# A change to a kernel

A Trainium2 kernel in Tile. Each change is traced through the code before it is run; then its result is given, and at the end why.

## The inputs

From the reference program:

~~~python
kernel_name = 'mk_pixart_seq_d1_seqx_r4_5fe24f'
~~~

The reference program's inputs, by name, type and shape:

~~~text
x: float32 [16, 256, 256]
cond_1024: float32 [16, 256]
ctx_1024: float32 [16, 256, 256]
L0_xcond_W_mod: float32 [256, 1536]
L0_xcond_b_mod: float32 [1536]
L0_xcond_W_qkv: float32 [256, 768]
L0_xcond_b_qkv: float32 [768]
L0_xcond_W_proj: float32 [256, 256]
L0_xcond_b_proj: float32 [256]
L0_xcond_W_qc: float32 [256, 256]
L0_xcond_b_qc: float32 [256]
L0_xcond_W_kvc: float32 [256, 512]
L0_xcond_b_kvc: float32 [512]
L0_xcond_W_cproj: float32 [256, 256]
L0_xcond_b_cproj: float32 [256]
L0_xcond_W_mlp1: float32 [256, 1024]
L0_xcond_b_mlp1: float32 [1024]
L0_xcond_W_mlp2: float32 [1024, 256]
L0_xcond_b_mlp2: float32 [256]
~~~

## The kernel

This version passes the check below. Parts that the changes do not touch are left out, as marked.

~~~python
from collections import defaultdict
from itertools import islice, zip_longest
from contextlib import ExitStack
import concourse.bass as bass
import concourse.tile as tile
from concourse import mybir
from concourse.masks import make_identity
from concourse._compat import with_exitstack
F32 = mybir.dt.float32
F32R = mybir.dt.float32r
AF = mybir.ActivationFunctionType
ALU = mybir.AluOpType
AX = mybir.AxisListType
P = 128
EPS = 1e-6
@with_exitstack
def pixart_block(
    ctx: ExitStack,
    tc: tile.TileContext,
    x, cond, ctxt,
    W_mod, b_mod, W_qkv, W_proj, b_proj, W_qc, W_kvc,
    W_cproj, b_cproj, W_mlp1, W_mlp2, b_mlp2, bias_rows,
    out,
):
    nc = tc.nc
    B, N, H = x.shape
    NH = 16
    HD = H // NH
    SCALE = HD ** -0.5
    NT = N // P
    KC = H // P
    MLP = W_mlp1.shape[1]
    NF = MLP // P
    class InOrder:
        def __init__(self, eng, on):
            self.eng, self.on = eng, on
        def __getattr__(self, op):
            f = getattr(self.eng, op)
            def issue(*a, **k):
                i = f(*a, **k)
                return tc.keep_in_program_order(i) if self.on else i
            return issue
    E_ = {'M': ((-17, -12, -10, -1, 1), (0, 3, 4, 7, 9), (8, 11, 13, 15)), 'LN': {'s': 'pool', 'c': 'pool', 'q': 'pool'}, 'ON': (1, 1, 1), 'H': (7, 11, 14, 15), 'AP': 23, 'DV': (0, 1), 'HP': (1, 0), 'W1P': [(-9, 1), (-8, 1), (-7, 1), (-6, 1), (-5, 1), (-5, 5), (-4, 1), (-4, 3), (-4, 5), (-3, 1), (-3, 3), (-3, 5), (-2, 1)], 'W2P': [(-4, 7), (-3, 0), (-3, 4), (-3, 6), (-3, 7), (-2, 2), (-2, 4), (-2, 6), (-1, 0), (-1, 1)], 'PRE': 'z0qp z0kp load rest ld2 one0 silu b12 brow L0a turn L0b b4 L0d scale T0t sc1 hik lok T0h T0l b4 shift b4 hiq L1a L1b bk loq K0a K0b K0x K0yp L1d T1t K0l T1h K0s Q0a Q0m bq Q0h Q0x Q0yp T1l Q0l Q0s z1kp z1qp K1a K1b hiv lov Q1a Q1b K1x K1y K1l K1s Q1x Q1y Q1l Q1s L2a L2b L2c V0a V0b bv b5 ld3', 'SL': {(-1, 0): 'V1a', (-1, 1): 'T2t T2h T2p vone z2kp z2qp', (-1, 2): 'V1b', (-1, 3): 'rest', (-1,4): 'M0 rest one1 ld4', (-1, 5): 'K2a L3a', (-1, 6): 'K2m L3b L3p L3c', (-1, 7): 'd3 one2 rest', (0, 0): 'd6 rest', (0, 1): 'rest', (0, 2): 'd3', (0, 4): 'rest', (1, 0): 'rest', (1, 2): 'rest', (1, 4): 'rest', (30, 0): 'd3', (30, 1): 'd2', (30, 2): 'd3', (30, 5): 'd3', (31, 1): 'd2'}}
    PE = InOrder(nc.tensor, True)
    ACT, DVE, POOL, SP = (InOrder(e, True) for e in (nc.scalar, nc.vector, nc.gpsimd, nc.sync))
    const = ctx.enter_context(tc.tile_pool(name="const", bufs=1))
    work = ctx.enter_context(tc.tile_pool(name="work", bufs=2))
    dram = ctx.enter_context(tc.tile_pool(name="dram", bufs=2, space=bass.MemoryType.DRAM))
    psum = ctx.enter_context(tc.tile_pool(name="psum", bufs=2, space=bass.MemoryType.PSUM))
    LONG, SHORT = "gen", "tr"
    ps_turn = [0]
    def ps_gen(name, tag=None):
        if tag is None and ps_turn[0] is not None:
            ps_turn[0] ^= 1
            tag = (SHORT, LONG)[ps_turn[0]]
        tag = tag or SHORT
        return psum.tile([P, 512], F32, tag=tag, name=name, bufs=2)
    wz = const.tile([P, P], F32, name="wz")
    DVE.memset(wz, 0.0)
    ident = const.tile([P, P], F32, name="ident")
    make_identity(nc, ident)
    mhalf = const.tile([P, 2], F32, name="mhalf")
    POOL.memset(mhalf, -0.5)
    big = [const.tile([P, 2, 8, N], F32R, name=f"big{i}") for i in range(3)]
    vts = [const.tile([P, NT, NH, 32], F32, name=f"v{i}") for i in range(3)]
    wself = const.tile([P, 16, H], F32R, name="wself")
    ones = const.tile([8, N], F32, name="ones")
    DVE.memset(ones, 1.0)
    BMOD, BQKV, BQC, BKVC, BM1 = 0, 12, 18, 20, 24
    ct_ = work.tile([B, 2, H], F32, tag="qkh", name="c_sb", bufs=3)
    c_sb, th = ct_[:, 0], ct_[:, 1]
    SP.dma_start(c_sb, cond)
    X = {}
    def tok(ap, b):
        return ap[b].rearrange("(t p) h -> p t h", p=P)
    def load_x(b):
        X[b] = work.tile([P, NT, H], F32, tag="x", name=f"x_{b}", bufs=5)
        SP.dma_start(X[b], tok(x, b))
    brow = const.tile([32, P], F32, name="brow")
    def stage(w_ap, c0, name, tag="pt", bufs=5, t=None, q=SP):
        if t is None:
            t = work.tile([P, KC, H], F32, tag=tag, name=name, bufs=bufs)
        q.dma_start(t, w_ap[:, c0:c0 + H].rearrange("(k p) c -> p k c", p=P))
        return t
    def apart(w):
        return w.rearrange("p k (q c) -> p k c q", c=KC)
    def chunks_of(w):
        return w.rearrange("p k (c q) -> p k c q", c=KC)
    def split(hi, lo, src, eng=POOL, hp=0):
        (DVE, POOL, ACT)[E_['HP'][hp]].tensor_copy(hi, src) if E_['HP'][hp] < 2 else ACT.copy(hi, src)
        eng.tensor_tensor(lo, src, hi, ALU.subtract)
    def stage_rows(t, w_ap):
        for i in range(4):
            r = i % 2 * P + i // 2 * 64
            SP.dma_start(t[32 * i:32 * i + 32], w_ap[r:r + 64].rearrange("(g q) c -> q g c", q=32))
    def wtile(name, c):
        return [const.tile([P, KC, c], F32R, name=f"{name}{s}") for s in ("h", "l")]
# ... lines 98 to 100 left out
    cpT = const.tile([P, 12, B], F32, name="cpT")
    bqkv = const.tile([P, 6, B], F32, name="bqkv")
    sc1 = const.tile([P, 2, 2, B], F32, name="sc1")
    bT = const.tile([P, 32], F32, name="bT")
    bP = const.tile([P, 2, 2, KC], F32, name="bP")
    sT = const.tile([P, KC, B], F32, name="sT")
    cb = const.tile([P, H], F32, name="cb")
    gd = dram.tile([B, 4, H], F32, name="gd", bufs=1)
    cd = dram.tile([1, H], F32, name="cd", bufs=1)
    st = psum.tile([P, 2, 512], F32, tag="st", name="st", bufs=1)
    sp = psum.tile([P, 2, 512], F32, tag="s", name="s", bufs=1)
    spots = []
    def cols(dst, src, rhs, bias, name, stack=False):
        pst = st[:, len(spots) % 2, 2 * B * len(spots):]
        spots.append(name)
        n = 0
        for w in src:
            for t in range(w.shape[2] // P):
                for k in range(KC):
                    PE.matmul(pst[:, n * B:(n + 1) * B], w[:, k, t::2] if stack else w[:, k, t * P:(t + 1) * P], rhs[:, k],
                              start=(k == 0), stop=(k == KC - 1))
                n += 1
        DVE.tensor_tensor(dst, pst[:, :n * B].rearrange("p (n b) -> p n b", b=B),
                          bias.unsqueeze(2).to_broadcast([P, n, B]), ALU.add)
    def cols_wide(dst, w, lhs, bias, name):
        row = work.tile([B, H], F32, tag="xg", name=f"row_{name}")
        pst = ps_gen(f"ps_{name}")
        for k in range(KC):
            PE.matmul(pst[:B, :H], lhs[:, k], w[:, k], start=(k == 0), stop=(k == KC - 1))
        ACT.copy(row, pst[:B, :H])
        yield
        pst = ps_gen(f"psc_{name}")
        for n in range(KC):
            PE.transpose(pst[:, n * B:(n + 1) * B], row[:, n * P:(n + 1) * P], ident[:B, :B])
        DVE.tensor_tensor(dst, pst[:, :KC * B].rearrange("p (n b) -> p n b", b=B),
                          bias.unsqueeze(2).to_broadcast([P, KC, B]), ALU.add)
    def busy(n, where):
        for _ in range(n):
            PE.matmul(where[:, :P], wz, wz, start=True, stop=True)
    ts = [work.tile([P, 2, KC, H], F32, tag="pt", name=f"wf{i}", bufs=5) for i in range(3)]
    wm0, wm1, wk, wq, wv = (ts[i // 2][:, i % 2] for i in range(5))
    dummy = const.tile([P, 2], F32, name="dummy")
    def f_load():
        X[0] = work.tile([P, NT, H], F32, tag="x", name="x_0", bufs=5)
        ACT.dma_start(X[0], tok(x, 0))
        for i, r in enumerate((BQKV, BQC)):
            ACT.dma_start(bP[:, i], bias_rows[r:r + 4].rearrange("(s r) (q c) -> (r q) s c", r=2, c=KC))
        stage(W_mod, H, "", t=wm1)
        SP.dma_start(brow, bias_rows)
        stage(W_qkv, H, "", t=wk)
        stage(W_mod, 0, "", t=wm0)
        stage(W_qkv, 0, "", t=wq)
        load_x(1)
        stage(W_qkv, 2 * H, "", t=wv)
    def f_silu():
        ACT.activation(dummy, mhalf, AF.Tanh)
        ACT.activation(th, c_sb, AF.Tanh, scale=0.5)
        DVE.scalar_tensor_tensor(th, th, 1.0, c_sb, ALU.add, ALU.mult)
    def f_turn():
        pst = st[:, 1, 480:]
        for k in range(KC):
            PE.transpose(pst[:, k * B:(k + 1) * B], th[:, k * P:(k + 1) * P], ident[:B, :B])
        ACT.mul(sT.rearrange("p k b -> p (k b)"), pst[:, :KC * B], 0.5)
    def f_brow():
        pst = sp[:, 1, :32]
        PE.transpose(pst[:, :32], brow, ident[:32, :32])
        ACT.copy(bT, pst[:, :32])
    def f_scale():
        cols(cpT[:, 2:4], [wm1], sT, bT[:, BMOD + 2:BMOD + 4], "scale")
    def f_sc1():
        DVE.tensor_scalar(sc1[:, 0], cpT[:, 2:4], 1.0, None, ALU.add)
    def f_shift():
        cols(cpT[:, 0:2], [wm0], sT, bT[:, BMOD:BMOD + 2], "shift")
    def f_b(i):
        w = (wq, wk, wv)[i]
        cols(bqkv[:, 2 * i:2 * i + 2], [w], cpT, bP[:, 0, i] if i < 2 else bT[:, BQKV + 4:BQKV + 6],
             "b" + "qkv"[i], i < 2)
    def f_hi(i):
        src, dst = (wq, wk, wv)[i], (Wq, Wk, Wv)[i][0]
        if i < 2:
            src, dst = apart(src), chunks_of(dst)
        ACT.copy(dst, src)
    def f_lo(i):
        w = (Wq, Wk, Wv)[i]
        if i < 2:
            POOL.tensor_tensor(chunks_of(w[1]), apart((wq, wk)[i]), chunks_of(w[0]), ALU.subtract)
        else:
            DVE.tensor_tensor(w[1], wv, w[0], ALU.subtract)
    def setup_rest():
        gb = work.tile([B, 2, 2, H], F32, tag="pt", name="gb", bufs=5)
        gA, bb = gb[:, 0], gb[:, 1]
        bc = const.tile([1, H], F32, name="bc")
# ... lines 193 to 218 left out
        stage_rows(wcp, W_cproj)
        wkc, wqc = stage(W_kvc, 0, "wkc_f", "g", 3), stage(W_qc, 0, "wqc_f", "c", 2)
        wvc = stage(W_kvc, H, "wvc_f", "x1", 6)
        yield
        split(Wp[0], Wp[1], wp)
# ... lines 224 to 233 left out
    def layernorm(src, name):
        o = Box()
        def stats():
            o.st = work.tile([P, NT, 6], F32, tag="bnst", bufs=4, name=f"st_{name}")
            for t in range(NT):
                DVE.bn_stats(o.st[:, t], src()[:, t])
        def rstd(power=True):
            o.mv = work.tile([P, NT, 2], F32, tag="bnmv", bufs=4, name=f"mv_{name}")
            for t in range(NT):
                DVE.bn_aggr(o.mv[:, t], o.st[:, t])
            o.rs = work.tile([P, NT], F32, tag="rstd", bufs=4, name=f"rs_{name}")
            DVE.tensor_scalar(o.rs, o.mv[:, :, 1], EPS, None, ALU.add)
            if power:
                o.pow()
        def pow():
            POOL.tensor_tensor(o.rs, o.rs, mhalf, ALU.pow)
        def apply(eng=E_['LN'].get(name[0])):
            o.xn = work.tile([P, NT, H], F32, tag="xn", name=f"xn_{name}", bufs=3)
            if eng == "act":
                nb = work.tile([P, NT], F32, tag="nb", name=f"nb_{name}")
                DVE.scalar_tensor_tensor(nb, o.mv[:, :, 0], -1.0, o.rs, ALU.mult, ALU.mult)
            for t in range(NT):
                if eng == "act":
                    ACT.activation(o.xn[:, t], src()[:, t], AF.Identity, bias=nb[:, t:t + 1],
                                   scale=o.rs[:, t:t + 1])
                else:
                    (DVE if eng == "dve" else POOL).tensor_scalar(
                        o.xn[:, t], src()[:, t], o.mv[:, t, 0:1], o.rs[:, t:t + 1],
                        ALU.subtract, ALU.mult)
        o.steps, o.pow = [stats, rstd, apply], pow
        return o
    def transposed(src, name, scale=None, pool=False):
        o = Box()
        def turn():
            o.ps = ps_gen(f"psT_{name}", SHORT)
            for f in range(KC):
                for t in range(NT):
                    PE.transpose(o.ps[:, f * N + t * P:f * N + (t + 1) * P],
                                 src()[:, t, f * P:(f + 1) * P], ident)
        def high():
            hi = work.tile([P, KC, N], F32R, tag="xTh", name=f"xTh_{name}", bufs=4)
            lo = work.tile([P, KC, N], F32R, tag="xTl", name=f"xTl_{name}", bufs=4)
            o.xT = (hi, lo)
            if scale is None:
                ACT.copy(hi.rearrange("p k n -> p (k n)"), o.ps)
            else:
                for f in range(KC):
                    ACT.activation(hi[:, f], o.ps[:, f * N:(f + 1) * N], AF.Identity, scale=scale[f])
        def low():
            hi, lo = o.xT
            if scale is None:
                DVE.tensor_tensor(lo.rearrange("p k n -> p (k n)"), o.ps,
                                  hi.rearrange("p k n -> p (k n)"), ALU.subtract)
            else:
                for f in range(KC):
                    DVE.scalar_tensor_tensor(lo[:, f], o.ps[:, f * N:(f + 1) * N], scale[f],
                                             hi[:, f], ALU.mult, ALU.subtract)
        def full():
            o.y = work.tile([P, KC, N], F32, tag="y", name=f"y_{name}", bufs=1)
            if scale is None:
                ACT.copy(o.y.rearrange("p k n -> p (k n)"), o.ps)
            else:
                for f in range(KC):
                    ACT.activation(o.y[:, f], o.ps[:, f * N:(f + 1) * N], AF.Identity, scale=scale[f])
        def rest_pool():
            hi, lo = o.xT
            POOL.tensor_tensor(lo, o.y, hi, ALU.subtract)
        def low_pool():
            full()
            rest_pool()
        o.full, o.rest_pool = full, rest_pool
        o.parts = [turn, high, low]
        o.low_pool = low_pool
        o.turn, o.high, o.low = turn, high, low_pool if pool else low
        return o
    def mm3(dst, W, f, xT):
        n = 0
        for k in range(KC):
            for a, b in ((W[0], xT[0]), (W[0], xT[1]), (W[1], xT[0])):
                PE.matmul(dst, a[:, k, f * P:(f + 1) * P], b[:, k],
                          start=(n == 0), stop=(n == 3 * KC - 1))
                n += 1
    def mm3_tok(dst, xT, t, W, kn=KC, start=True, stop=True):
        n = 0
        for k in range(kn):
            for a, b in ((xT[0], W[0]), (xT[0], W[1]), (xT[1], W[0])):
                PE.matmul(dst, a[:, k, t * P:(t + 1) * P], b[:, k],
                          start=(start and n == 0), stop=(stop and n == 3 * kn - 1))
                n += 1
    def lane(o, half):
        rows = slice(half * 64, half * 64 + 64)
        for low in (False, True):
# ... lines 326 to 339 left out
    def lanes(x, y):
        if x:
            x.ps, x.fresh = ps_gen(f"ps_{x.name}", LONG), True
        return zip_longest(*(lane(o, half) for half, o in enumerate((x, y)) if o))
    def run(steps, n=12):
        for _ in islice(steps, n):
            pass
    def to_stack(W, src, bias, dst, which, name):
        o = Box()
        lo_row = (2, 1)[which]
        o.W, o.src, o.tok, o.name = W, src, False, name
        def first():
            o.ps = ps_gen(f"ps_{name}", LONG)
            mm3(o.ps[:, 0:N], W, 0, src.xT)
        def third():
            mm3(o.ps[:, N:], W, 1, src.xT)
        def second():
            third()
            high()
        def high():
            o.hi = work.tile([P, KC, N], F32R, tag="qkh", name=f"h_{name}", bufs=3)
            for f in range(KC):
                ACT.activation(o.hi[:, f], o.ps[:, f * N:(f + 1) * N], AF.Identity, bias=bias[f])
        def low():
            o.lo = work.tile([P, KC, N], F32R, tag="qkl", name=f"l_{name}", bufs=3)
            for f in range(KC):
                DVE.scalar_tensor_tensor(o.lo[:, f], o.ps[:, f * N:(f + 1) * N], bias[f], o.hi[:, f],
                                         ALU.add, ALU.subtract)
        def low_pool():
            o.lo = work.tile([P, KC, N], F32R, tag="qkl", name=f"l_{name}", bufs=3)
            y = work.tile([P, KC, N], F32, tag="y", name=f"y_{name}", bufs=1)
            for f in range(KC):
                ACT.activation(y[:, f], o.ps[:, f * N:(f + 1) * N], AF.Identity, bias=bias[f])
            POOL.tensor_tensor(o.lo, y, o.hi, ALU.subtract)
        def send(part, q=SP):
            row = (0, 3 - lo_row, lo_row)[part]
            q.dma_start(dst[row:row + 4 * 31 + 1:4].bitcast(F32), (o.hi if part < 2 else o.lo).bitcast(F32))
# ... lines 377 to 380 left out
        o.high, o.low = high, low
        o.send_high = lambda: [send(part) for part in range(2)]
        o.send_low = lambda: send(2)
        o.steps = [first, second]
        return o
    def to_v(W, src, vt, name):
        o = Box()
        o.W, o.src, o.tok, o.name = W, src, True, f"v_{name}"
        def first():
            o.ps = ps_gen(f"psv_{name}", SHORT)
            mm3_tok(o.ps[:, 0:H], src.xT, 0, W)
        def second():
            mm3_tok(o.ps[:, H:], src.xT, 1, W)
            keep()
        def keep():
            ACT.copy(vt[:, :, :, 0:2 * HD:2], o.ps.rearrange("p (t h i) -> p t h i", t=NT, h=NH))
        o.steps = [first, second]
# ... lines 398 to 400 left out
    G = {}
    X2d = dram.tile([B, N, H], F32, name="x2d", bufs=1)
    def load(u):
        if u.kind == "s":
            load_x(u.b)
        else:
            u.ct = work.tile([P, NT, H], F32, tag="c", name=f"c_{u.b}")
            SP.dma_start(u.ct, tok(ctxt, u.b))
    def bc_t(ap):
        return ap.unsqueeze(1).to_broadcast([P, NT, H])
    def build_pre(u):
        b = u.b
        u.mx = None
        if u.kind == "s":
            ln = layernorm(lambda: X[b], f"s{b}")
            u.ln = [ln]
            T = transposed(lambda: ln.xn, f"s{b}", [sc1[:, 0, f, b:b + 1] for f in range(KC)])
# ... lines 418 to 421 left out
        else:
            lc = layernorm(lambda: u.ct, f"c{b}")
            lx = layernorm(lambda: X1[b], f"q{b}")
            u.ln = [lc, lx]
            Tc = transposed(lambda: lc.xn, f"c{b}", pool=True)
            Tx = transposed(lambda: lx.xn, f"q{b}", pool=True)
            u.T = [Tc, Tx]
            u.K = to_stack(Wkc, Tc, [bP[:, 1, 1, f:f + 1] for f in range(KC)], u.k, 1, f"kc{b}")
            u.Q = to_stack(Wqc, Tx, [bP[:, 1, 0, f:f + 1] for f in range(KC)], u.q, 0, f"qc{b}")
            u.V = to_v(Wvc, Tc, u.v, f"c{b}")
    def build_post(u):
        b, name = u.b, f"{u.kind}{u.b}"
        W = Wp if u.kind == "s" else Wcp
        o = Box()
        def begin():
            if u.kind == "c":
                return
            G[b] = work.tile([P, 2, H], F32, tag="g", name=f"g_{b}", bufs=3)
            SP.dma_start(G[b].rearrange("p a h -> p (a h)"),
                         gd[b, 0:2].rearrange("a h -> (a h)").partition_broadcast(P))
        def gate():
            if u.kind == "c":
                return
            o.xg = work.tile([P, NT, H], F32, tag="xg", name=f"xg_{b}")
            POOL.tensor_tensor(o.xg, X[b], bc_t(G[b][:, 1]), ALU.add)
        def pull(G):
            if G == 0:
                o.U = work.tile([P, KC, N], F32, tag="U", name=f"U_{name}")
                o.S = work.tile([64, 64], F32, tag="S", name=f"S_{name}")
            SP.dma_start(o.S[32 * G:32 * G + 32], u.oT[1:98:32, G])
            SP.dma_start(o.U[64 * G:64 * G + 64], u.oT[0:P - 1:2, G])
        def recip():
            DVE.reciprocal(o.S, o.S)
        def spread():
            o.rd = dram.tile([2, 4, 2 * N], F32, tag="rd", name=f"rd_{name}")
            SP.dma_start(o.rd, o.S)
        def back():
            o.R = work.tile([P, KC, N], F32, tag="R", name=f"R_{name}", bufs=1)
            SP.dma_start(o.R, o.rd.rearrange("g h n -> (g h) n").unsqueeze(1).to_broadcast([8, HD, 2 * N]))
        def norm():
            POOL.tensor_tensor(o.U, o.U, o.R, ALU.mult)
        aT = Box()
        def high():
            aT.xT = [work.tile([P, KC, N], F32R, tag=f"xT{c}", name=f"xT{c}_a{name}", bufs=4) for c in "hl"]
            DVE.tensor_copy(aT.xT[0], o.U)
        def low():
            POOL.tensor_tensor(aT.xT[1], o.U, aT.xT[0], ALU.subtract)
        def proj(t, tag=LONG):
            if t == 0:
                o.ps = ps_gen(f"psP_{name}", tag)
            mm3_tok(o.ps[:, t * H:(t + 1) * H], aT.xT, t, W)
        def end():
            t1 = work.tile([P, NT, H], F32, tag="t1", name=f"t1_{name}")
            o.t1 = t1
            ACT.copy(t1.rearrange("p t h -> p (t h)"), o.ps)
        def add():
            t1 = o.t1
            if u.kind == "s":
                POOL.tensor_tensor(t1, t1, bc_t(G[b][:, 0]), ALU.mult)
                X1[b] = work.tile([P, NT, H], F32, tag="x1", name=f"x1_{b}", bufs=6)
                POOL.tensor_tensor(X1[b], o.xg, t1, ALU.add)
            else:
                POOL.tensor_tensor(t1, t1, X1[b], ALU.add)
                o.out = t1
        def store():
            if u.kind == "c":
                SP.dma_start(tok(X2d, b), o.out)
        o.W, o.src, o.tok, o.name = W, aT, True, f"P_{name}"
        o.begin, o.gate, o.proj, o.end, o.add, o.store = begin, gate, proj, end, add, store
        o.pull, o.recip, o.spread, o.back, o.norm, o.high, o.low = pull, recip, spread, back, norm, high, low
        u.post = o
    def heads(g):
        return [(par, 2 * g + j) for j in range(2) for par in range(2)]
    turn_of_s = [0]
    def s_tile(u, g, par, t, bank=None, home=sp):
# ... lines 497 to 507 left out
        if u.mx is None:
            u.mx = work.tile([P, 2, 2, 4, NT], F32, tag="mx", name=f"mx_{u.n}", bufs=3)
# ... lines 510 to 519 left out
    def m_part(u, hf):
        pst = ps_gen(f"psm_{u.n}_{hf}", SHORT)
        PE.transpose(pst[:16, :P], u.mx[:, hf].rearrange("p r a t -> p (r a t)"), ident)
        m = work.tile([16, P], F32R, tag="m", name=f"m_{u.n}_{hf}", bufs=1)
        ACT.mul(m, pst[:16, :P], -1.0)
        SP.dma_start(u.q[63:P:64, 4 * hf:4 * hf + 4, :].bitcast(F32), m.bitcast(F32))
    def t_part(u, pair, par):
        for c in range(NT):
            PE.matmul(st[:, par, c * N:(c + 1) * N],
                      u.k[par * 64:par * 64 + 64, pair, c * P:(c + 1) * P],
                      u.q[par * 64:par * 64 + 64, pair, :], start=True, stop=True)
            if c == 0:
                yield
        yield
    def exp(u, pair):
        u.pt[pair] = work.tile([P, 2, NT, N], F32, tag="pt", name=f"pt_{u.n}_{pair}", bufs=5)
        ACT.activation(u.pt[pair].rearrange("p r c n -> p (r c n)"), st.rearrange("p r n -> p (r n)"),
                       AF.Exp, scale=SCALE)
    later = []
    def exps():
        for f in later:
            f()
        later.clear()
    def in_turn(*pieces):
        for _ in range(2):
            for f in pieces:
                next(f)
    def av_part(u, g):
        if g % 2 == 0:
            u.po = ps_gen(f"o_{u.n}_{g}", SHORT).rearrange("p (g n) -> p g n", g=2)
        for c in range(NT):
            for h in range(4):
                par, pair = h // 2, 2 * g + h % 2
                PE.matmul(u.po[h * 32:(h + 1) * 32, g % 2], u.v[:, c, par * 8 + pair], u.pt[pair][:, par, c],
                          start=(c == 0), stop=(c == NT - 1), tile_position=(0, h * 32))
        if g % 2 == 1:
            if g == 1:
                u.oT = work.tile([P, 2, 2, N], F32, tag="oT", name=f"oT_{u.n}", bufs=1)
            ACT.copy(u.oT[:, g // 2].rearrange("p g n -> p (g n)"), u.po.rearrange("p g n -> p (g n)"))
    AHEAD = 5
    seq = [("s", b) for b in range(AHEAD)]
    for b in range(B):
        if b + AHEAD < B:
            seq.append(("s", b + AHEAD))
        seq.append(("c", b))
    units = []
    for n, (kind, b) in enumerate(seq):
        u = Box()
        u.n, u.kind, u.b = n, kind, b
        u.qk, u.v = big[n % 3], vts[n % 3]
        u.q, u.k = u.qk[:, 0], u.qk[:, 1]
        u.pt = {}
        units.append(u)
    nu = len(units)
    M = {}
    def mlp_load(b):
        m = M[b] = Box()
        m.h, m.hT = {}, {}
        m.xt = work.tile([P, NT, H], F32, tag="x", name=f"x2_{b}", bufs=5)
        SP.dma_start(m.xt, tok(X2d, b))
        m.ln = layernorm(lambda: m.xt, f"m{b}")
    def mlp_bias(b):
        POOL.tensor_tensor(M[b].xt, M[b].xt, bc_t(cb), ALU.add)
    def mlp_stats(b):
        M[b].ln.steps[0]()
        M[b].ln.steps[1]()
    def mlp_apply(b):
        M[b].ln.steps[2]("dve")
    def mlp_residual(b):
        m = M[b]
        m.g = work.tile([P, 2, H], F32, tag="g", name=f"gm_{b}", bufs=3)
        SP.dma_start(m.g.rearrange("p a h -> p (a h)"),
                     gd[b, 2:4].rearrange("a h -> (a h)").partition_broadcast(P))
        m.xg = work.tile([P, NT, H], F32, tag="xg", name=f"xmg_{b}")
        DVE.tensor_tensor(m.xg, m.xt, bc_t(m.g[:, 1]), ALU.add)
    def mlp_T(b):
        m = M[b]
        pst = ps_gen(f"psT_m{b}", SHORT)
        for f in range(KC):
            for t in range(NT):
                PE.transpose(pst[:, f * N + t * P:f * N + (t + 1) * P],
                             m.ln.xn[:, t, f * P:(f + 1) * P], ident)
        y = work.tile([P, KC, N], F32, tag="y", name=f"xTf_m{b}", bufs=1)
        hi, lo = (Wkc, Wqc)[b % 2]
# ... lines 604 to 613 left out
        m.xT = (hi, lo)
    NCH = NF // 2
    def mlp_first(b, c, park=None):
        ph = ps_gen(f"ph_{b}_{c}", LONG).rearrange("p (j n) -> p j n", j=2)
        for j in range(2):
            mm3(ph[:, j], W1, 2 * c + j, M[b].xT)
        if park is not None:
            kept = work.tile([P, 2, N], F32, tag=park[0], name=f"hk_{b}_{c}", bufs=park[1])
            for j in range(2):
                f = BM1 + 2 * c + j
                DVE.tensor_scalar(kept[:, j], ph[:, j], bT[:, f:f + 1], None, ALU.add)
            ph = kept
        M[b].h[c] = ph
    def mlp_gelu(b, c):
        ph = M[b].h.pop(c)
        hf = work.tile([P, 2, N], F32, tag="pt", name=f"hf_{b}_{c}", bufs=5)
        hh = work.tile([P, 2, N], F32R, tag="qkh", name=f"hh_{b}_{c}", bufs=3)
        hl = work.tile([P, 2, N], F32R, tag="qkl", name=f"hl_{b}_{c}", bufs=3)
        for dst in (hf, hh):
# ... lines 633 to 635 left out
            for j in range(2):
                f = BM1 + 2 * c + j
                ACT.activation(dst[:, j], ph[:, j], AF.Gelu_apprx_tanh, bias=bT[:, f:f + 1])
        POOL.tensor_tensor(hl, hf, hh, ALU.subtract)
        M[b].hT[c] = (hh, hl)
    def mlp_second(b, c):
        m = M[b]
        hT = m.hT.pop(c)
        if c == 0:
            m.po = [(sp, st)[b % 2][:, t, :H] for t in range(NT)]
        for t in range(NT):
            mm3_tok(m.po[t], hT, t, [W2[0][:, 2 * c:2 * c + 2], W2[1][:, 2 * c:2 * c + 2]],
                    kn=2, start=(c == 0), stop=(c == NCH - 1))
        if c == NCH - 1:
            t1 = work.tile([P, NT, H], F32, tag="t1", name=f"mt_{b}")
            for t in range(NT):
                DVE.tensor_tensor(t1[:, t], m.po[t], m.g[:, 0], ALU.mult)
            y = work.tile([P, NT, H], F32, tag="x1", name=f"y_{b}", bufs=6)
            DVE.tensor_tensor(y, m.xg, t1, ALU.add)
            SP.dma_start(tok(out, b), y)
    W1P, W2P = E_['W1P'], E_['W2P']
    W1 = [wself[:, 8 * i:8 * i + 8].rearrange("p (k c) h -> p k (c h)", k=KC) for i in range(2)]
    W2 = [big[2][:, 0], big[2][:, 1]]
    def mlp_w1():
        wf = []
        SP.dma_start(cb, cd[0].partition_broadcast(P))
        for j in range(4):
            wf.append(stage(W_mlp1, j * H, f"w1_{j}", "x"))
            yield
        wm = []
        for c in (3, 4):
            wm.append(stage(W_mod, c * H, f"wmod{c}", "g", 3))
            yield
        parts = (cols_wide(cpT[:, 6 + k:8 + k], wm[k // 2], sT, bT[:, BMOD + 6 + k:BMOD + 8 + k], f"cpm{k}")
                 for k in (0, 2))
        mod = (x for p in parts for x in (p, p))
        def cut(j):
            c = slice(j * H, (j + 1) * H)
            split(W1[0][:, :, c], W1[1][:, :, c], wf[j], hp=1)
        m = next(mod)
        next(m)
# ... lines 677 to 689 left out
        yield
        next(m, None)
        DVE.tensor_scalar(sc1[:, 1], cpT[:, 8:10], 1.0, None, ALU.add)
    def mlp_w2():
        wf = []
        for j in range(4):
            wf.append(work.tile([P, 2, H], F32, tag="x", name=f"w2_{j}", bufs=5))
            SP.dma_start(wf[j], W_mlp2[j * H:(j + 1) * H].rearrange("(k p) c -> p k c", p=P))
            yield
        wgm = stage(W_mod, 5 * H, "wgm", "g", 3)
        gB, bb = [work.tile([B, 2, H], F32, tag="c", name=n) for n in ("gB", "bb2")]
        SP.dma_start(bb[:, 0], b_mod[5 * H:6 * H].partition_broadcast(B))
        SP.dma_start(bb[:, 1], b_mlp2.partition_broadcast(B))
        for j, t in enumerate(wf):
            yield
            split(W2[0][:, 2 * j:2 * j + 2], W2[1][:, 2 * j:2 * j + 2], t, hp=1)
        yield
        pst = ps_gen("ps_gm")
        for k in range(KC):
            PE.matmul(pst[:B, :H], sT[:, k], wgm[:, k], start=(k == 0), stop=(k == KC - 1))
        DVE.tensor_tensor(gB[:, 0], pst[:B, :H], bb[:, 0], ALU.add)
        DVE.tensor_tensor(gB[:, 1], bb[:, 1], gB[:, 0], ALU.mult)
        SP.dma_start(gd[:, 2:4], gB)
    for u in units:
        build_pre(u)
        build_post(u)
    at = defaultdict(list)
    w1, w2, rest = mlp_w1(), mlp_w2(), setup_rest()
    u0, u1 = units[:2]
    def one_rows(i):
        for par in range(2):
            SP.dma_start(big[i][par * 64 + 63:par * 64 + 64, 1].bitcast(F32), ones)
    u2 = units[2]
    word = {}
# ... lines 724 to 778 left out
    ACT.on, POOL.on, SP.on = E_['ON']
    at_end = defaultdict(list)
    def end(p, f, *a):
        at_end[p // 16 - 1, p % 16].append(lambda: f(*a))
# ... lines 783 to 787 left out
    def unit(n):
        return units[n] if 0 <= n < nu else None
    def visit(n, k, home=sp):
        v, e = unit(n + 1), k
        s = []
        if v:
            s = [s_tile(v, e // 2, par, e % 2, par, home) for par in range(2)]
        if n < 0:
            in_turn(*s)
            return
        t = [t_part(units[n], k, par) for par in range(2)]
        in_turn(*s)
        in_turn(*t)
        later.append(lambda: exp(units[n], k))
    def beat(n, k):
        if n < 0:
            visit(n, k, (st, sp)[k % 2])
            return
        cur, prev, nxt = unit(n), unit(n - 1), unit(n + 1)
        q2, q3, q4 = (v if v and v.n >= m else None
                      for v, m in zip(map(unit, (n + 2, n + 3, n + 4)), (1, 2, 3)))
        p1, p2, p3 = (v and v.post for v in map(unit, (n - 1, n - 2, n - 3)))
        alone = n > nu - 3
        lc = q4 if q4 and q4.kind == "c" else None
        ls = q4 if q4 and q4.kind == "s" else None
        lx = q3 if q3 and q3.kind == "c" else None
        late = lx and lx.b in (0, B - 1)
        early = lc if lc and lc.b not in (0, B - 1) else None
        if k == 0 and q2:
            q2.K.high()
            q2.K.send_high()
        if k == 2 and q2 and n:
            q2.V.keep()
        if k == 4 and q2:
            q2.Q.high()
            q2.Q.send_high()
        if k == 6:
            if q2 and not n:
                q2.V.keep()
            if p2 and not alone:
                p2.end()
        visit(n, k)
        if k == 0:
            if cur:
                m_part(cur, 1)
            exps()
            if prev:
                av_part(prev, 3)
            if q3:
                q3.T[0].turn()
            if q2:
                q2.K.low()
                q2.K.send_low()
            if p3:
                p3.add()
            if p2:
                p2.norm()
            if ls and n > 0:
                load(ls)
        elif k == 1:
            exps()
            run(lanes(q2 and q2.Q, q2 and n and q2.V))
            if prev:
                p1.pull(1)
            if q3:
                q3.T[0].high()
            if p2:
                p2.high()
                p2.low()
            if lc:
                lc.ln[0].steps[0]()
                lc.ln[0].steps[1]()
                lc.ln[0].steps[2]()
        elif k == 2:
            exps()
            if cur:
                av_part(cur, 0)
            if q3 and q3.kind == "s":
                q3.T[0].low()
            elif q3:
                q3.T[0].full()
                q3.T[0].rest_pool()
            if late:
                for f in lx.ln[1].steps:
                    f()
            if p1:
                p1.gate()
        elif k == 3:
            exps()
            if alone and p2:
                p2.proj(0)
                p2.proj(1)
            elif n:
                run(lanes(p2, q2 and q2.Q))
            else:
                run(lanes(q2.V, q2.Q))
            if prev:
                p1.recip()
                p1.spread()
        elif k == 4:
            if nxt:
                m_part(nxt, 0)
            exps()
            if alone:
                p2.end()
            if cur:
                av_part(cur, 1)
            if lx:
                lx.T[1].turn()
            if q2:
                q2.Q.low()
                q2.Q.send_low()
            if p3:
                p3.store()
            if ls and not late:
                ls.ln[0].steps[0]()
                ls.ln[0].steps[1](False)
        elif k == 5:
            exps()
            run(lanes(q3 and q3.K, (None if alone else p2) if n else q2.V))
            if cur:
                cur.post.pull(0)
            if prev:
                p1.back()
            if lx:
                lx.T[1].high()
            if ls and late:
                for f in ls.ln[0].steps:
                    f()
            elif ls:
                ls.ln[0].pow()
                ls.ln[0].steps[2]()
            if early:
                early.ln[1].steps[0]()
            v = unit(n + 5)
            if v and v.kind == "c":
                load(v)
        elif k == 6:
            exps()
            if cur:
                cur.post.begin()
                av_part(cur, 2)
            if lx:
                lx.T[1].full()
                lx.T[1].rest_pool()
            if early:
                early.ln[1].steps[1]()
                early.ln[1].steps[2]()
        elif k == 7:
            exps()
            run(lanes(q3 and q3.V, q3 and q3.K))
            if n == nu - 1:
                p2.add()
                p2.store()
    ps_turn[0] = None
    for n in range(-1, nu):
        ACT.on = E_['ON'][0] or n >= nu - 1
        for k in range(8):
            beat(n, k)
            for f in at[n, k]:
                f()
            if (n - nu, k) in W1P:
                next(w1, None)
            if (n - nu, k) in W2P:
                next(w2, None)
            for q in (2 * k, 2 * k + 1):
# ... lines 954 to 956 left out
    av_part(last, 3)
    o, o1 = last.post, units[-2].post
    pst = iter([lambda: o.pull(1), lambda: (o1.norm(), o1.high(), o1.low()),
                lambda: (o.recip(), o.spread()), lambda: o1.proj(0, SHORT), lambda: o1.proj(1),
                lambda: (o1.end(), o1.add(), o1.store(), o.back()), lambda: None,
                lambda: (o.norm(), o.high(), o.low()), lambda: None,
                lambda: o.proj(0, SHORT), lambda: o.proj(1), lambda: (o.end(), o.add(), o.store())])
    chunks = [(b, c) for b in range(B) for c in range(NCH)]
    mlp_first(*chunks[4])
# ... lines 966 to 970 left out
        ACT.on = i < E_['AP']
# ... lines 972 to 990 left out
_P = 'L0_xcond_'
_INS = ['x', 'cond_1024', 'ctx_1024'] + [_P + n for n in (
    'W_mod', 'b_mod', 'W_qkv', 'W_proj', 'b_proj', 'W_qc', 'W_kvc',
    'W_cproj', 'b_cproj', 'W_mlp1', 'W_mlp2', 'b_mlp2')] + ['bias_rows']
_OUTS = [((16, 256, 256), 'float32')]
def _layout(inputs):
    import numpy as _np
    def heads_inner(a):
        s = a.shape
        return a.reshape(s[:-1] + (s[-1] // 128, 8, 16)).swapaxes(-1, -2).reshape(s)
# ... lines 1001 to 1008 left out
def kernel(**inputs):
# ... lines 1010 to 1016 left out
    for name, a in _layout(inputs).items():
        arrays[f"in_{name}_dram"] = a
        args.append(nc.dram_tensor(f"in_{name}_dram", a.shape, _mybir.dt.from_np(a.dtype), kind="ExternalInput").ap())
    for i, (shape, dtype) in enumerate(_OUTS):
        dt = _mybir.dt.from_np(_np.dtype(dtype))
        args.append(nc.dram_tensor(f"out_{i}_dram", shape, dt, kind="ExternalOutput").ap())
# ... lines 1023 to 1027 left out
~~~

## The check

Each version is built for the chip and then run in the instruction-level simulator with its race detector on. The run must end, and the outputs must be finite and agree with the reference within bounds. A version can fail by a data race, a semaphore race, a deadlock, NaN or inf, wrong values, a read of memory that it has not written, or a refusal by the build. The simulator fills memory that was never written with NaN and refuses most reads of bytes that still belong to an earlier tile. Tile gives a tile its slot at its first write; tiles of one tag take their slots in the order in which the code first writes them, while other ready work may be reordered; a deadlock over slots is found when the kernel is built.

## Change 1, to the kernel above

~~~diff
--- before.py
+++ after.py
@@ -40,7 +40,7 @@
                 i = f(*a, **k)
                 return tc.keep_in_program_order(i) if self.on else i
             return issue
-    E_ = {'M': ((-17, -12, -10, -1, 1), (0, 3, 4, 7, 9), (8, 11, 13, 15)), 'LN': {'s': 'pool', 'c': 'pool', 'q': 'pool'}, 'ON': (1, 1, 1), 'H': (7, 11, 14, 15), 'AP': 23, 'DV': (0, 1), 'HP': (1, 0), 'W1P': [(-9, 1), (-8, 1), (-7, 1), (-6, 1), (-5, 1), (-5, 5), (-4, 1), (-4, 3), (-4, 5), (-3, 1), (-3, 3), (-3, 5), (-2, 1)], 'W2P': [(-4, 7), (-3, 0), (-3, 4), (-3, 6), (-3, 7), (-2, 2), (-2, 4), (-2, 6), (-1, 0), (-1, 1)], 'PRE': 'z0qp z0kp load rest ld2 one0 silu b12 brow L0a turn L0b b4 L0d scale T0t sc1 hik lok T0h T0l b4 shift b4 hiq L1a L1b bk loq K0a K0b K0x K0yp L1d T1t K0l T1h K0s Q0a Q0m bq Q0h Q0x Q0yp T1l Q0l Q0s z1kp z1qp K1a K1b hiv lov Q1a Q1b K1x K1y K1l K1s Q1x Q1y Q1l Q1s L2a L2b L2c V0a V0b bv b5 ld3', 'SL': {(-1, 0): 'V1a', (-1, 1): 'T2t T2h T2p vone z2kp z2qp', (-1, 2): 'V1b', (-1, 3): 'rest', (-1,4): 'M0 rest one1 ld4', (-1, 5): 'K2a L3a', (-1, 6): 'K2m L3b L3p L3c', (-1, 7): 'd3 one2 rest', (0, 0): 'd6 rest', (0, 1): 'rest', (0, 2): 'd3', (0, 4): 'rest', (1, 0): 'rest', (1, 2): 'rest', (1, 4): 'rest', (30, 0): 'd3', (30, 1): 'd2', (30, 2): 'd3', (30, 5): 'd3', (31, 1): 'd2'}}
+    E_ = {'M': ((-17, -12, -10, -1, 1), (0, 3, 4, 7, 9), (8, 11, 13, 15)), 'LN': {'s': 'pool', 'c': 'pool', 'q': 'pool'}, 'ON': (1, 1, 1), 'H': (7, 11, 14, 15), 'AP': 23, 'DV': (0, 1), 'HP': (1, 0), 'W1P': [(-9, 1), (-8, 1), (-7, 1), (-6, 1), (-5, 1), (-5, 5), (-4, 1), (-4, 3), (-4, 5), (-3, 1), (-3, 3), (-3, 5), (-2, 1)], 'W2P': [(-4, 7), (-3, 0), (-3, 4), (-3, 6), (-3, 7), (-2, 2), (-2, 4), (-2, 6), (-1, 0), (-1, 1)], 'PRE': 'z0qp z0kp load rest ld2 one0 silu b12 brow L0a turn L0b b4 L0d scale T0t sc1 hik lok T0h T0l b4 shift b4 hiq L1a L1b bk loq K0a K0b K0x K0yp L1d T1t K0l T1h K0s Q0a Q0m bq Q0h Q0x Q0yp T1l Q0l Q0s z1kp z1qp K1a K1b hiv lov Q1a Q1b K1x K1y K1l K1s Q1x Q1y Q1l Q1s L2a L2b L2c V0a V0b bv b5 ld3', 'SL': {(-1, 0): 'V1a', (-1, 1): 'T2t T2h T2p vone z2kp z2qp', (-1, 2): 'V1b', (-1, 3): 'rest', (-1,4): 'M0 rest one1 ld4', (-1, 5): 'K2a L3a', (-1, 6): 'K2m L3b L3p L3c', (-1, 7): 'd3 one2 rest', (0, 0): 'd6 rest', (0, 1): 'rest', (0, 4): 'rest', (1, 0): 'rest', (1, 2): 'rest', (1, 4): 'rest', (30, 0): 'd3', (30, 1): 'd2', (30, 2): 'd3', (30, 5): 'd3', (31, 1): 'd2'}}
     PE = InOrder(nc.tensor, True)
     ACT, DVE, POOL, SP = (InOrder(e, True) for e in (nc.scalar, nc.vector, nc.gpsimd, nc.sync))
     const = ctx.enter_context(tc.tile_pool(name="const", bufs=1))
@@ -74,7 +74,7 @@
     def tok(ap, b):
         return ap[b].rearrange("(t p) h -> p t h", p=P)
     def load_x(b):
-        X[b] = work.tile([P, NT, H], F32, tag="x", name=f"x_{b}", bufs=5)
+        X[b] = work.tile([P, NT, H], F32, tag="x", name=f"x_{b}", bufs=6)
         SP.dma_start(X[b], tok(x, b))
     brow = const.tile([32, P], F32, name="brow")
     def stage(w_ap, c0, name, tag="pt", bufs=5, t=None, q=SP):
@@ -141,7 +141,7 @@
     wm0, wm1, wk, wq, wv = (ts[i // 2][:, i % 2] for i in range(5))
     dummy = const.tile([P, 2], F32, name="dummy")
     def f_load():
-        X[0] = work.tile([P, NT, H], F32, tag="x", name="x_0", bufs=5)
+        X[0] = work.tile([P, NT, H], F32, tag="x", name="x_0", bufs=6)
         ACT.dma_start(X[0], tok(x, 0))
         for i, r in enumerate((BQKV, BQC)):
             ACT.dma_start(bP[:, i], bias_rows[r:r + 4].rearrange("(s r) (q c) -> (r q) s c", r=2, c=KC))
@@ -242,10 +242,10 @@
             for t in range(NT):
                 DVE.bn_aggr(o.mv[:, t], o.st[:, t])
             o.rs = work.tile([P, NT], F32, tag="rstd", bufs=4, name=f"rs_{name}")
-            DVE.tensor_scalar(o.rs, o.mv[:, :, 1], EPS, None, ALU.add)
             if power:
                 o.pow()
         def pow():
+            POOL.tensor_scalar(o.rs, o.mv[:, :, 1], EPS, None, ALU.add)
             POOL.tensor_tensor(o.rs, o.rs, mhalf, ALU.pow)
         def apply(eng=E_['LN'].get(name[0])):
             o.xn = work.tile([P, NT, H], F32, tag="xn", name=f"xn_{name}", bufs=3)
@@ -260,7 +260,11 @@
                     (DVE if eng == "dve" else POOL).tensor_scalar(
                         o.xn[:, t], src()[:, t], o.mv[:, t, 0:1], o.rs[:, t:t + 1],
                         ALU.subtract, ALU.mult)
-        o.steps, o.pow = [stats, rstd, apply], pow
+        def stat(t):
+            if t == 0:
+                o.st = work.tile([P, NT, 6], F32, tag="bnst", bufs=4, name=f"st_{name}")
+            DVE.bn_stats(o.st[:, t], src()[:, t])
+        o.steps, o.pow, o.stat = [stats, rstd, apply], pow, stat
         return o
     def transposed(src, name, scale=None, pool=False):
         o = Box()
@@ -447,8 +451,8 @@
         def pull(G):
             if G == 0:
                 o.U = work.tile([P, KC, N], F32, tag="U", name=f"U_{name}")
-                o.S = work.tile([64, 64], F32, tag="S", name=f"S_{name}")
-            SP.dma_start(o.S[32 * G:32 * G + 32], u.oT[1:98:32, G])
+                o.S = work.tile([P, 32], F32, tag="S", name=f"S_{name}")
+            SP.dma_start(o.S[64 * G:64 * G + 64], u.oT[1:98:32, G])
             SP.dma_start(o.U[64 * G:64 * G + 64], u.oT[0:P - 1:2, G])
         def recip():
             DVE.reciprocal(o.S, o.S)
@@ -463,7 +467,7 @@
         aT = Box()
         def high():
             aT.xT = [work.tile([P, KC, N], F32R, tag=f"xT{c}", name=f"xT{c}_a{name}", bufs=4) for c in "hl"]
-            DVE.tensor_copy(aT.xT[0], o.U)
+            POOL.tensor_copy(aT.xT[0], o.U)
         def low():
             POOL.tensor_tensor(aT.xT[1], o.U, aT.xT[0], ALU.subtract)
         def proj(t, tag=LONG):
@@ -552,10 +556,13 @@
                 par, pair = h // 2, 2 * g + h % 2
                 PE.matmul(u.po[h * 32:(h + 1) * 32, g % 2], u.v[:, c, par * 8 + pair], u.pt[pair][:, par, c],
                           start=(c == 0), stop=(c == NT - 1), tile_position=(0, h * 32))
-        if g % 2 == 1:
-            if g == 1:
+        if g == 3:
+            o_out(u, 1)
+    def o_out(u, half):
+        if True:
+            if half == 0:
                 u.oT = work.tile([P, 2, 2, N], F32, tag="oT", name=f"oT_{u.n}", bufs=1)
-            ACT.copy(u.oT[:, g // 2].rearrange("p g n -> p (g n)"), u.po.rearrange("p g n -> p (g n)"))
+            ACT.copy(u.oT[:, half].rearrange("p g n -> p (g n)"), u.po.rearrange("p g n -> p (g n)"))
     AHEAD = 5
     seq = [("s", b) for b in range(AHEAD)]
     for b in range(B):
@@ -575,7 +582,7 @@
     def mlp_load(b):
         m = M[b] = Box()
         m.h, m.hT = {}, {}
-        m.xt = work.tile([P, NT, H], F32, tag="x", name=f"x2_{b}", bufs=5)
+        m.xt = work.tile([P, NT, H], F32, tag="x", name=f"x2_{b}", bufs=6)
         SP.dma_start(m.xt, tok(X2d, b))
         m.ln = layernorm(lambda: m.xt, f"m{b}")
     def mlp_bias(b):
@@ -660,7 +667,7 @@
         wf = []
         SP.dma_start(cb, cd[0].partition_broadcast(P))
         for j in range(4):
-            wf.append(stage(W_mlp1, j * H, f"w1_{j}", "x"))
+            wf.append(stage(W_mlp1, j * H, f"w1_{j}", "x", 6))
             yield
         wm = []
         for c in (3, 4):
@@ -693,7 +700,7 @@
     def mlp_w2():
         wf = []
         for j in range(4):
-            wf.append(work.tile([P, 2, H], F32, tag="x", name=f"w2_{j}", bufs=5))
+            wf.append(work.tile([P, 2, H], F32, tag="x", name=f"w2_{j}", bufs=6))
             SP.dma_start(wf[j], W_mlp2[j * H:(j + 1) * H].rearrange("(k p) c -> p k c", p=P))
             yield
         wgm = stage(W_mod, 5 * H, "wgm", "g", 3)
@@ -813,6 +820,7 @@
         lx = q3 if q3 and q3.kind == "c" else None
         late = lx and lx.b in (0, B - 1)
         early = lc if lc and lc.b not in (0, B - 1) else None
+        soon = lx if lx and not late else None
         if k == 0 and q2:
             q2.K.high()
             q2.K.send_high()
@@ -833,15 +841,15 @@
             exps()
             if prev:
                 av_part(prev, 3)
-            if q3:
-                q3.T[0].turn()
             if q2:
                 q2.K.low()
                 q2.K.send_low()
-            if p3:
+            if late and p3:
                 p3.add()
             if p2:
                 p2.norm()
+                p2.high()
+                p2.low()
             if ls and n > 0:
                 load(ls)
         elif k == 1:
@@ -849,27 +857,22 @@
             run(lanes(q2 and q2.Q, q2 and n and q2.V))
             if prev:
                 p1.pull(1)
-            if q3:
-                q3.T[0].high()
-            if p2:
-                p2.high()
-                p2.low()
             if lc:
                 lc.ln[0].steps[0]()
-                lc.ln[0].steps[1]()
-                lc.ln[0].steps[2]()
+            if soon:
+                soon.ln[1].steps[1]()
+                soon.ln[1].steps[2]()
         elif k == 2:
             exps()
             if cur:
                 av_part(cur, 0)
-            if q3 and q3.kind == "s":
-                q3.T[0].low()
-            elif q3:
-                q3.T[0].full()
-                q3.T[0].rest_pool()
+            if q3:
+                q3.T[0].turn()
             if late:
                 for f in lx.ln[1].steps:
                     f()
+            if p3 and not late:
+                p3.add()
             if p1:
                 p1.gate()
         elif k == 3:
@@ -884,6 +887,12 @@
             if prev:
                 p1.recip()
                 p1.spread()
+            if q3:
+                q3.T[0].high()
+                if q3.kind == "s":
+                    q3.T[0].low()
+                else:
+                    q3.T[0].full()
         elif k == 4:
             if nxt:
                 m_part(nxt, 0)
@@ -892,50 +901,57 @@
                 p2.end()
             if cur:
                 av_part(cur, 1)
-            if lx:
-                lx.T[1].turn()
+            if soon:
+                soon.T[1].turn()
             if q2:
                 q2.Q.low()
                 q2.Q.send_low()
+            if q3 and q3.kind == "c":
+                q3.T[0].rest_pool()
             if p3:
                 p3.store()
-            if ls and not late:
-                ls.ln[0].steps[0]()
-                ls.ln[0].steps[1](False)
         elif k == 5:
             exps()
             run(lanes(q3 and q3.K, (None if alone else p2) if n else q2.V))
             if cur:
-                cur.post.pull(0)
-            if prev:
-                p1.back()
-            if lx:
-                lx.T[1].high()
-            if ls and late:
-                for f in ls.ln[0].steps:
-                    f()
-            elif ls:
-                ls.ln[0].pow()
-                ls.ln[0].steps[2]()
-            if early:
-                early.ln[1].steps[0]()
+                o_out(cur, 0)
+            if soon:
+                soon.T[1].high()
+            if lc:
+                lc.ln[0].steps[1]()
+                lc.ln[0].steps[2]()
+            if ls:
+                ls.ln[0].stat(0)
             v = unit(n + 5)
             if v and v.kind == "c":
                 load(v)
+            if prev:
+                p1.back()
         elif k == 6:
             exps()
             if cur:
                 cur.post.begin()
                 av_part(cur, 2)
-            if lx:
-                lx.T[1].full()
-                lx.T[1].rest_pool()
-            if early:
-                early.ln[1].steps[1]()
-                early.ln[1].steps[2]()
+                cur.post.pull(0)
+            if late:
+                lx.T[1].turn()
+            if soon:
+                soon.T[1].full()
+                soon.T[1].rest_pool()
+            if ls:
+                ls.ln[0].stat(1)
         elif k == 7:
             exps()
             run(lanes(q3 and q3.V, q3 and q3.K))
+            if late:
+                lx.T[1].high()
+                lx.T[1].full()
+                lx.T[1].rest_pool()
+            if ls:
+                ls.ln[0].steps[1]()
+                ls.ln[0].steps[2]()
+            if early:
+                early.ln[1].steps[0]()
             if n == nu - 1:
                 p2.add()
                 p2.store()
~~~

### Trace

1. Diff in order.
 - `SL`: `(0, 2): 'd3'` goes.
 - Tag "x": 5 to 6 buffers at `x_{b}`, `x_0`, `x2_{b}`, `w1_{j}`, `w2_{j}`.
 - `rstd`/`pow`: the EPS add moves from DVE to POOL, inside `pow`. A per-block `stat(t)` is added.
 - `S`: [64, 64] becomes [P, 32], pulled into `64 * G`.
 - Post `high`: DVE copy becomes POOL copy.
 - `av_part`: the copy to `oT` becomes `o_out`; half 0 is called at k=5, half 1 stays in g==3.
 - `beat`: T[0] turn k=0 to k=2, high/low to k=3, rest_pool k=4; post high/low to k=0; `add` to k=2 unless late; context layernorm split k=1/k=5; q-layernorm k=7 then k=1; `T[1]` of late units k=6/k=7; s layernorm k=5..7; `pull(0)` k=6.

2. Space. H=256, N=256, KC=NT=2, B=16. An "x" tile is 2048 B, so the diff adds 2048 B and `S` gives back 2×(256−128)=256 B.
 - In KiB, `big` is 48, `vts` 12, `wself` 16. `W1` overlays `wself`, so its sixteen rows plausibly hold the four self weights, leaving four `wtile` pairs at 4 = 16; those lines are left out.
 - Work, in KiB: pt 20, x 12, xTh and xTl 16, qkh and qkl 12, xn 6, y 2, g 6, c 4, x1 12, xg 4, U 4, R 2, t1 4, oT 4. Together 200 KiB = 204800 B.
 - Small constants (wz, ident, ones, brow, cb, bc, cpT, bqkv, sc1, bT, bP, sT, mhalf, dummy) are about 6368 B. bnst, bnmv, rstd, mx, m, S are about 1664 B.
 - The sum is 212832 B against about 208 KiB. It fits only with the smaller `S`. An unseen const tile would break it; the Trainium skill's SBUF page gives the limit only as approximately 208 KiB. This stays a residual risk.

3. `S` layout. `u.oT[1:98:32, G]` is 4 partitions × 512 values = 2048 = 64×32. Flat order fills rows 0..63 for G=0 and 64..127 for G=1. `SP.dma_start(o.rd, o.S)` reads 4096 values flat into [2,4,512]: row 64 is flat 2048, which is `rd[1]`. Old and new agree, and `recip` follows both pulls.

4. `pow`. `POOL.tensor_scalar(o.rs, o.mv[:, :, 1], EPS, None, ALU.add)` reads SBUF and writes all of `o.rs` before the pow reads it. Tile orders the same-engine pair, which matters because the GPSIMD page says the cores may overlap consecutive instructions. Every printed path reaches `o.pow()`, by default `power` or explicitly. The prologue words are left out; `L3p` is consistent with an explicit call.

5. POOL copy to F32R. Does POOL produce this type already? `HP`=(1,0) makes `split` use POOL's `tensor_copy` into F32R weights, and `low` writes F32R on POOL. Both operands are SBUF. Closed.

6. `oT` and `po`. Beat n: k=2 allocates `po`; g=0 and g=1 write it at k=2 and k=4; `o_out(cur, 0)` copies at k=5; g=2 rebinds `u.po` only at k=6; `pull(0)` follows at k=6. `oT` has one buffer: its previous reader, `p1.pull(1)`, is at k=1 of the same beat. For the last unit, n=31 runs k=5 and k=6, then the tail calls `av_part(last,3)`, which calls `o_out(u, 1)` before `o.pull(1)`. Closed.

7. SHORT banks, two slots. At k=2 `po` takes one and T[0] the other. At k=3 high plus low (or full) release T[0]. At k=4 `m_part` and then `T[1].turn` use that one in sequence. `po` frees at k=5; `av_part` g=2 takes it at k=6; T[1] frees with full at k=6. For late units (n=3, 28) turn is k=6 and full k=7, before `m_part` at the next k=0. `W1P` steps at k=1, 3 and 5 run after the beat, when one slot is free. `rest` at (1, 2) would meet both slots held if it used PSUM; its body is partly left out, so nothing is concluded from it.

8. "y", one buffer. T[0].full at k=3 and rest_pool at k=4 now straddle a beat. Could `mlp_T` fall between? The `M` positions map to n−nu of −3, −2 and −1, so n≥29, where unit n+3≥32 does not exist. T[1].full at k=6 follows rest_pool. Closed.

9. "xTh"/"xTl", four slots. Post writes at k=0 and is read at k=3 and k=5; T[0] writes at k=3, T[1] at k=5 or 7; their readers end by the next k=3. At k=3 at most two old ones, post and the new T[0] are live: four. By k=5 the old two are done. For n=0, V runs at k=3 and k=5 with `T2`, still within four.

10. "xg", two slots. `gate` for unit u runs at beat u+1, `add` at u+3. At beat 4, `xg` for unit 3 needs the slot of unit 1, and `p3.add()` for unit 1 is at k=2 immediately above `p1.gate()`. At late beat 3 the add is at k=0. On in-order POOL the release comes first. Closed.

11. X1 availability. c0 at n=3 is late: add k=0, layernorm k=2. c1 (unit 8): `early` at n=4, k=7; s1's add is n=4, k=2. c14 (unit 30): n=26, k=7; s14 (unit 23) adds at n=26, k=2. c15 is late at n=28: s15 (unit 25) adds at k=0. "x1" holds at most six: s_b allocates at beat 2b−2 while c_{b−6} has released at 2b−3.

12. `early`/`soon` pair. Stats at beat n, k=7, for unit n+4; at beat n+1 the same unit is q3, so `soon` does rstd and apply at k=1, and `T[1].turn` reads at k=4. `late` takes exactly the b that `early` excludes. xn_c is written at k=5, turned at the next k=2; s is written at k=7, turned at the next k=2. "xn" never needs more than three.

13. Layernorm s. `load(ls)` at k=0, `stat(0)` k=5, `stat(1)` k=6, rstd k=7; unit 4 at n=0 uses `ld4` from beat −1. "c" tiles: `load(v)` at k=5 follows the apply, two slots. "t1" and "g" releases at k=2 and k=4 precede the next writes at k=6.

14. Weighing: no printed line fails. The riskiest new order is `xg` reuse against the delayed `add`, closed by `p3.add()` standing before `p1.gate()`. What remains is the tight SBUF sum (a build refusal) and the unseen `rest` step at (1, 2). The forecast is a pass.

Verdict before the run: it passes the check (chance of passing: 77 in 100).

### Result

The version passed the check. It also gave the right result on a Trainium2 chip.

## Why change 1 passed

A near version deadlocked:

~~~text
DeadlockException: Deadlock detected!
Tile xg_3_1804 (needed by I-1805, InstTensorTensor from kernel.py::40) is waiting for a slot of tag 'xg' of pool 'work' (bufs=2); all of that tag's slots are held by xg_1_1174, xg_2_1488.
Tile g_4_1949 (needed by I-1950, InstDMACopy from kernel.py::40) is waiting for a slot of tag 'g' of pool 'work' (bufs=3); all of that tag's slots are held by g_1_1006, g_2_1316, g_3_1625.
If the tiles on a line above must be live at the same time, raise bufs= for their tag or give some of them another tag.
  line 1039, in kernel: with _tile.TileContext(nc, schedule_with_timeline_sim=True) as tc:
~~~

From that version to this one:

~~~diff
--- before.py
+++ after.py
@@ -872,8 +872,8 @@
                 for f in lx.ln[1].steps:
                     f()
+            if p3 and not late:
+                p3.add()
             if p1:
                 p1.gate()
-            if p3 and not late:
-                p3.add()
         elif k == 3:
             exps()
~~~

The tightest place was tag `xg`, two slots. `gate` takes one when POOL first writes `o.xg` at beat u+1; the slot is freed by `POOL.tensor_tensor(X1[b], o.xg, t1, ALU.add)` in `add`, at beat u+3. So at beat 4, k=2, unit 3's `gate` needs the slot that unit 1's `add` gives back. `E_['ON']` keeps POOL in program order, and `p3.add()` stands directly above `p1.gate()`.

The near version had the two the other way round. Its message names this wait: `xg_3_1804` needed by I-1805, an InstTensorTensor, slots held by `xg_1_1174` and `xg_2_1488`. I-1805 is unit 3's `gate`: in the printed code only `gate` names a tile `xg_{b}`, and unit 3 is s3; the freeing `add` was queued behind it on POOL and could never issue. The second line follows from the first: `g_4_1949` (`begin` of unit 4) waits for `g_1_1006`, which the same `add` reads through `G[b][:, 0]`.

Beat 3 escaped because `late` is true there (unit 6 is c0) and the add runs at k=0. Before the change every `p3.add()` ran at k=0, ahead of `gate` at k=2.

The rule comes from the code (slot count and program order) and is confirmed by the message; the deadlock was found at build, so that version never reached a chip.

The trace in hindsight. Step 10 decided it: it picked beat 4, units 3 and 1, and the order of `p3.add()` and `p1.gate()`, exactly the pair in the near version's message.

Two steps are too wide, without harm to the verdict. Step 13 puts the next `t1` write at k=6, but in the last two beats `alone` calls `p2.end()` at k=4, above `p3.store()`; the two slots of `t1` cover that. Step 4 leans on the overlap of the GPSIMD cores, but that hazard is a read of what a different core wrote, and the operands of this pair cover the same partitions from 0, so each core reads its own result. The space sum of step 2 recounts to 200 KiB of large tiles, 6368 B and 1664 B, 212832 B in all.

The result settles that SBUF fits and that `rest` at (1, 2) does not jam the SHORT slots. Step 2's `wself` contents and `wtile` count, step 4's prologue words, step 7's `rest` and step 8's mapping of `M` to beats rested on left-out lines or inference.

To carry over. When a change delays the last read of a tile whose tag is full, check that on an in-order engine the freeing instruction is still issued before the instruction that first writes the next tile of that tag.
